# A change to a kernel

A Trainium2 kernel in raw Bass. Each change is traced through the code before it is run; then its result is given, and at the end why.

## The inputs

From the reference program:

~~~python
kernel_name = 'mk_adj_preln_d2_adj_512_bb5bd6'
~~~

The reference program's inputs, by name, type and shape:

~~~text
x: float32 [64, 256, 512]
adj: float32 [64, 256, 256]
L0_gnn_Wq_w: float32 [512, 512]
L0_gnn_Wq_b: float32 [512]
L0_gnn_Wk_w: float32 [512, 512]
L0_gnn_Wk_b: float32 [512]
L0_gnn_Wv_w: float32 [512, 512]
L0_gnn_Wv_b: float32 [512]
L1_gnn_W: float32 [512, 512]
L1_gnn_b: float32 [512]
~~~

## The kernel

This version passes the check below. Parts that the changes do not touch are left out, as marked.

~~~python
import concourse.bass as bass
from concourse import mybir
from contextlib import ExitStack
B, N, D = 64, 256, 512
P = 128
NT = N // P
DC = D // P
EPS = 1e-5
def gnn_program(nc, x, adj, wq, bq, wk, bk, wv, bv, w, b, out):
    fp32, f32r = mybir.dt.float32, mybir.dt.float32r
    ALU, ACT, AX = mybir.AluOpType, mybir.ActivationFunctionType, mybir.AxisListType
    ctx = ExitStack()
    with ctx:
        def sb(name, shape, dt=fp32):
            return ctx.enter_context(nc.sbuf_tensor(name, shape, dt))
        def sem(name):
            return ctx.enter_context(nc.semaphore(name))
        def sems(name, n=2):
            return [sem(f"{name}{k}") for k in range(n)]
        m_hi, m_lo = sb("m_hi", [P, DC, D], f32r), sb("m_lo", [P, DC, D], f32r)
        wvt_hi, wvt_lo = sb("wvt_hi", [P, DC, D], f32r), sb("wvt_lo", [P, DC, D], f32r)
        w_hi, w_lo = sb("w_hi", [P, DC, D], f32r), sb("w_lo", [P, DC, D], f32r)
# ... lines 23 to 26 left out
        ident = sb("ident", [P, P])
        eye = sb("eye", [P, NT, N])
        ones = sb("ones", [P, P])
        ones_r = sb("ones_r", [P, 2], f32r)
        minus_half = sb("minus_half", [P, NT])
        bq_col, bk_col = sb("bq_col", [P, DC]), sb("bk_col", [P, DC])
        bq_wide = sb("bq_wide", [P, DC, P])
        bv_in, b_in = sb("bv_in", [1, D]), sb("b_in", [1, D])
        x_in = sb("x_in", [P, NT, D])
        adj_in = sb("adj_in", [P, NT, N])
        h = sb("h", [P, NT, D])
        ht_hi, ht_lo = sb("ht_hi", [P, DC, N], f32r), sb("ht_lo", [P, DC, N], f32r)
        g_hi, g_lo = sb("g_hi", [P, DC, N], f32r), sb("g_lo", [P, DC, N], f32r)
        adjt = sb("adjt", [P, NT, N])
        e = sb("e", [P, NT, N])
        p = sb("p", [P, NT, N])
        p_hi, p_lo = sb("p_hi", [P, NT, N], f32r), sb("p_lo", [P, NT, N], f32r)
        v_hi, v_lo = sb("v_hi", [P, NT, D], f32r), sb("v_lo", [P, NT, D], f32r)
        xb = sb("xb", [P, NT, D])
        hat = sb("hat", [P, NT, N])
        hat_hi, hat_lo = sb("hat_hi", [P, NT, N], f32r), sb("hat_lo", [P, NT, N], f32r)
# ... lines 48 to 51 left out
        wk_in = late[:, 2:4, :].rearrange("p a (c d) -> p (a c) d", d=D)
        x1, h1, x1b, y = (late[:, k, :].rearrange("p (t d) -> p t d", t=NT) for k in range(4))
        wv_in, w_in = sb("wv_in", [P, DC, D]), sb("w_in", [P, DC, D])
        unused_a = w_in[:, 0, :].rearrange("p (t n) -> p t n", t=NT)
        unused_h = w_in[:, 1:1 + NT, :]
        st_x, st_1 = sb("st_x", [P, NT, 6]), sb("st_1", [P, NT, 6])
        mv_x, mv_1 = sb("mv_x", [P, NT, 2]), sb("mv_1", [P, NT, 2])
        ve_x, ve_1 = sb("ve_x", [P, NT]), sb("ve_1", [P, NT])
        rs_x, rs_1 = sb("rs_x", [P, NT]), sb("rs_1", [P, NT])
        sc_1 = sb("sc_1", [P, NT])
        nb_x, nb_1 = sb("nb_x", [P, NT]), sb("nb_1", [P, NT])
        vk = sb("vk", [P, NT])
        rsum, rsum1 = sb("rsum", [P, NT]), sb("rsum1", [P, NT])
        dn, d = sb("dn", [P, NT]), sb("d", [P, NT])
        d_pair = sb("d_pair", [P, NT, 2], f32r)
        rinv = sb("rinv", [P, NT])
        s_sum, sd = sb("s_sum", [P, NT]), sb("sd", [P, NT])
        ps = ctx.enter_context(nc.psum_tensor("ps", [P, 8, 512], fp32))
        G, Z, HT, V, O1, AT, SV, R, O = 0, 2, 2, 4, 4, 6, 7, 2, 6
        consts_ready, ident_ready = sem("consts_ready"), sem("ident_ready")
        ident_zero = sem("ident_zero")
        wqk_loaded, wv_loaded, w_loaded = sem("wqk_loaded"), sem("wv_loaded"), sem("w_loaded")
# ... lines 74 to 77 left out
        w_hi_ready, w_lo_ready = sem("w_hi_ready"), sem("w_lo_ready")
        bq_wide_ready, rows_done, rows_ready = sem("bq_wide_ready"), sem("rows_done"), sem("rows_ready")
        x_loaded, adj_loaded, stored = sem("x_loaded"), sem("adj_loaded"), sem("stored")
        bn_x_done, mv_x_done, ve_x_done, rs_x_done, ln_x_ready = (
            sem("bn_x_done"), sem("mv_x_done"), sem("ve_x_done"), sem("rs_x_done"), sem("ln_x_ready"))
        bn_1_done, mv_1_done, ve_1_done, rs_1_done, sc_1_done, ln_1_ready = (
            sem("bn_1_done"), sem("mv_1_done"), sem("ve_1_done"), sem("rs_1_done"), sem("sc_1_done"),
            sem("ln_1_ready"))
        h_ready = sems("h_ready")
        rsum_ready, rsum1_ready, dn_ready, d_ready = (
            sem("rsum_ready"), sem("rsum1_ready"), sem("dn_ready"), sem("d_ready"))
        d_hi_ready, d_pair_ready = sem("d_hi_ready"), sem("d_pair_ready")
        at_done, adjt_ready = sem("at_done"), sem("adjt_ready")
        ht_done, ht_hi_ready, ht_lo_ready = sems("ht_done"), sems("ht_hi_ready"), sems("ht_lo_ready")
        vk_ready = sems("vk_ready")
        g_done, g_hi_ready, g_lo_ready = sems("g_done"), sems("g_hi_ready"), sems("g_lo_ready")
        v_done, v_hi_ready, v_lo_ready = sems("v_done"), sems("v_hi_ready"), sems("v_lo_ready")
        s_done, e_ready, p_ready = sems("s_done"), sems("e_ready"), sems("p_ready")
        p_hi_ready, p_lo_ready = sems("p_hi_ready"), sems("p_lo_ready")
        r_done, rinv_ready, o_done = sem("r_done"), sem("rinv_ready"), sems("o_done")
        xb_ready, x1_ready = sem("xb_ready"), sems("x1_ready")
        hat_hi_ready, hat_ready, hat_lo_ready = sem("hat_hi_ready"), sem("hat_ready"), sem("hat_lo_ready")
        h1_ready, h1_lo_ready = sems("h1_ready"), sems("h1_lo_ready")
        z_done, z_hi_ready, z_lo_ready = sems("z_done"), sems("z_hi_ready"), sems("z_lo_ready")
        sv_done, s_sum_ready, sd_ready, x1b_ready = (
            sem("sv_done"), sem("s_sum_ready"), sem("sd_ready"), sems("x1b_ready"))
        o1_done, y_ready = sems("o1_done"), sems("y_ready")
        block = ctx.enter_context(nc.Block())
        def steps(eng, step):
            step(0, prev=False, main=False, ahead=True)
            step(1, prev=False, main=True, ahead=True)
            step(2, prev=True, main=True, ahead=True, older=False)
            with eng.Fori(3, B) as this:
                step(this, prev=True, main=True, ahead=True)
            step(B, prev=True, main=True, ahead=False)
            step(B + 1, prev=True, main=False, ahead=False)
        @block.sync
        def _(sp):
            sp.dma_start(x_in[:], x[0].rearrange("(t p) d -> p t d", p=P)).then_inc(x_loaded, 16)
            sp.dma_start(adj_in[:], adj[0].rearrange("(t p) n -> p t n", p=P)).then_inc(adj_loaded, 16)
            sp.dma_start(wv_in[:], wv.rearrange("(c p) d -> p c d", p=P)).then_inc(wv_loaded, 16)
            sp.dma_start(w_in[:], w.rearrange("(c p) d -> p c d", p=P)).then_inc(w_loaded, 16)
            adj_flat, x_flat = adj.rearrange("g n m -> (g n m)"), x.rearrange("g n d -> (g n d)")
            def step(this, prev, main, ahead, older=True):
                if main and ahead:
                    adj_next = adj_flat[bass.ds(sp.snap(this * (N * N)), N * N)]
                    x_next = x_flat[bass.ds(sp.snap(this * (N * D)), N * D)]
                    sp.wait_ge(at_done, this)
                    sp.wait_ge(rsum_ready, this)
                    sp.dma_start(adj_in[:], adj_next.rearrange("(t p n) -> p t n", p=P, n=N)).then_inc(adj_loaded, 16)
                    sp.wait_ge(h_ready[1], this)
                    sp.wait_ge(xb_ready, this)
                    sp.dma_start(x_in[:], x_next.rearrange("(t p d) -> p t d", p=P, d=D)).then_inc(x_loaded, 16)
                if prev:
                    for t in range(NT):
                        sp.wait_ge(y_ready[t], this - 1)
                        sp.dma_start(out[this - 2, t * P:(t + 1) * P, :], y[:, t, :]).then_inc(stored, 16)
            steps(sp, step)
            sp.wait_ge(stored, B * 16 * NT)
        @block.gpsimd
        def _(pool):
            pool.memset(ident[:], 0.0)
            pool.memset(eye[:], 0.0).then_inc(ident_zero, 1)
            pool.wait_ge(ident_zero, 1)
            pool.affine_select(out=ident[:], in_=ident[:], compare_op=ALU.not_equal, fill=1.0,
                               base=0, pattern=[[-1, P]], channel_multiplier=1).then_inc(ident_ready, 1)
            pool.affine_select(out=eye[:], in_=eye[:], compare_op=ALU.not_equal, fill=1.0, base=0,
                               pattern=[[P, NT], [-1, N]], channel_multiplier=1)
            pool.memset(minus_half[:], -0.5).then_inc(ident_ready, 1)
            pool.wait_ge(consts_ready, 1)
            pool.wait_ge(ident_ready, 2)
            def step(this, prev, main, ahead, older=True):
                if prev:
                    pool.wait_ge(ve_1_done, this - 1)
                    pool.tensor_tensor(rs_1[:], ve_1[:], minus_half[:], ALU.pow).then_inc(rs_1_done, 1)
                if main:
                    if prev:
                        pool.wait_ge(d_pair_ready, this - 1)
                    pool.wait_ge(rsum_ready, this)
                    pool.tensor_tensor(rsum1[:], rsum[:], ones[:, 0:NT], ALU.add).then_inc(rsum1_ready, 1)
                    pool.wait_ge(rsum1_ready, this)
                    pool.tensor_tensor(dn[:], rsum1[:], minus_half[:], ALU.pow).then_inc(dn_ready, 1)
                    if prev:
                        pool.wait_ge(x1_ready[1], this - 1)
                    else:
                        pool.wait_ge(rows_ready, 1)
                    pool.wait_ge(x_loaded, this * 16)
                    for t in range(NT):
                        last = pool.tensor_tensor(xb[:, t, :], x_in[:, t, :], bv_row[:], ALU.add)
                    last.then_inc(xb_ready, 1)
                if ahead:
                    pool.wait_ge(ve_x_done, this + 1)
                    pool.tensor_tensor(rs_x[:], ve_x[:], minus_half[:], ALU.pow).then_inc(rs_x_done, 1)
                if main:
                    pool.wait_ge(adjt_ready, this)
                    if prev:
                        pool.wait_ge(sv_done, this - 1)
                    pool.tensor_tensor(hat_hi[:], adjt[:], eye[:], ALU.add).then_inc(hat_hi_ready, 1)
                    pool.tensor_tensor(hat[:], adjt[:], eye[:], ALU.add).then_inc(hat_ready, 1)
                    pool.wait_ge(hat_ready, this)
                    pool.tensor_tensor(hat_lo[:], hat[:], hat_hi[:].bitcast(fp32), ALU.subtract).then_inc(hat_lo_ready, 1)
            steps(pool, step)
        @block.scalar
        def _(act):
# ... lines 182 to 186 left out
            act.dma_start(bk_col[:], bk.rearrange("(c p) -> p c", p=P), allow_slow_non_contiguous=True).then_inc(biases_loaded, 16)
            def split_weights():
                for c in range(DC):
                    act.wait_ge(wvt_done, c + 1)
                    act.activation(wvt_hi[:, c, :], ps[:, 4 + c, :], ACT.Copy).then_inc(wvt_hi_ready, 1)
                for c in range(DC):
                    act.wait_ge(m_done, c + 1)
                    act.activation(m_hi[:, c, :], ps[:, c, :], ACT.Copy).then_inc(m_hi_ready, 1)
                act.wait_ge(w_loaded, 16)
                act.activation(w_hi[:], w_in[:], ACT.Copy).then_inc(w_hi_ready, 1)
            def step(this, prev, main, ahead, older=True):
                if prev:
                    act.wait_ge(ln_1_ready, this - 1)
                    for t in range(NT):
                        act.activation(h1[:, t, :], x1[:, t, :], ACT.Relu, scale=sc_1[:, t:t + 1],
                                       bias=nb_1[:, t:t + 1])
                        act.activation(h1_hi[:, t, :], x1[:, t, :], ACT.Relu, scale=sc_1[:, t:t + 1],
                                       bias=nb_1[:, t:t + 1]).then_inc(h1_ready[t], 1)
                if main:
                    for j in range(2):
                        act.wait_ge(g_done[j], this)
                        for m in range(2 * j, 2 * j + 2):
                            last = act.activation(g_hi[:, m, :], ps[:, G + j, m % 2 * N:m % 2 * N + N],
                                                  ACT.Identity, bias=u_col[:, m:m + 1])
                        last.then_inc(g_hi_ready[j], 1)
                if prev:
                    for j in range(2):
                        act.wait_ge(z_done[j], this - 1)
                        act.activation(z_hi[:, 2 * j:2 * j + 2, :].rearrange("p c n -> p (c n)"),
                                       ps[:, Z + j, :], ACT.Copy).then_inc(z_hi_ready[j], 1)
                if ahead:
                    act.wait_ge(ln_x_ready, this + 1)
                    for t in range(NT):
                        act.activation(h[:, t, :], x_in[:, t, :], ACT.Relu, scale=rs_x[:, t:t + 1],
                                       bias=nb_x[:, t:t + 1]).then_inc(h_ready[t], 1)
                    act.wait_ge(adj_loaded, (this + 1) * 16)
                    if main:
                        act.wait_ge(dn_ready, this)
                    else:
                        split_weights()
                        act.wait_ge(w_lo_ready, 1)
                    for t in range(NT):
                        last = act.activation(unused_a[:, t, :], adj_in[:, t, :], ACT.Copy,
                                              accum_out=rsum[:, t:t + 1])
                    last.then_inc(rsum_ready, 1)
                if main:
                    for t in range(NT):
                        act.wait_ge(v_done[t], this)
                        act.activation(v_hi[:, t, :], ps[:, V + t, :], ACT.Copy).then_inc(v_hi_ready[t], 1)
                    for t in range(NT):
                        act.wait_ge(s_done[t], this)
                        act.wait_ge(vk_ready[t], this)
                        act.activation(e[:, t, :], ps[:, G + t, 0:N], ACT.Exp,
                                       bias=vk[:, t:t + 1]).then_inc(e_ready[t], 1)
                    for t in range(NT):
                        act.wait_ge(p_ready[t], this)
                        act.activation(p_hi[:, t, :], p[:, t, :], ACT.Copy).then_inc(p_hi_ready[t], 1)
                if ahead:
                    act.wait_ge(at_done, this + 1)
                    if main:
                        act.wait_ge(hat_ready, this)
                    act.activation(adjt[:].rearrange("p t n -> p (t n)"), ps[:, AT, :],
                                   ACT.Copy).then_inc(adjt_ready, 1)
                    for j in range(2):
                        act.wait_ge(ht_done[j], this + 1)
                        act.activation(ht_hi[:, 2 * j:2 * j + 2, :].rearrange("p c n -> p (c n)"),
                                       ps[:, HT + j, :], ACT.Copy).then_inc(ht_hi_ready[j], 1)
            steps(act, step)
        @block.vector
        def _(dve):
            dve.memset(ones[:], 1.0).then_inc(consts_ready, 1)
            dve.wait_ge(consts_ready, 1)
            dve.tensor_copy(ones_r[:], ones[:, 0:2]).then_inc(consts_ready, 1)
            dve.wait_ge(biases_loaded, 64)
            for c in range(DC):
                last = dve.tensor_scalar(bq_wide[:, c, :], ones[:], bq_col[:, c:c + 1], None, ALU.mult)
            last.then_inc(bq_wide_ready, 1)
            def split_weights():
                for c in range(DC):
                    dve.wait_ge(wvt_hi_ready, c + 1)
                    dve.tensor_tensor(wvt_lo[:, c, :], ps[:, 4 + c, :], wvt_hi[:, c, :].bitcast(fp32),
                                      ALU.subtract).then_inc(wvt_lo_ready, 1)
                for c in range(DC):
                    dve.wait_ge(m_hi_ready, c + 1)
                    dve.tensor_tensor(m_lo[:, c, :], ps[:, c, :], m_hi[:, c, :].bitcast(fp32),
                                      ALU.subtract).then_inc(m_lo_ready, 1)
                dve.wait_ge(w_hi_ready, 1)
                dve.tensor_tensor(w_lo[:], w_in[:], w_hi[:].bitcast(fp32), ALU.subtract).then_inc(w_lo_ready, 1)
                dve.wait_ge(rows_done, 1)
                dve.tensor_copy(bv_row[:], ps[:, 4, :])
                dve.tensor_copy(b_row[:], ps[:, 5, :])
                dve.tensor_copy(c_row[:], ps[:, 6, :])
                dve.tensor_copy(u_col[:], ps[:, 7, 0:DC])
                dve.tensor_copy(bb_col[:], ps[:, 7, DC:DC + 1]).then_inc(rows_ready, 1)
                dve.wait_ge(rows_ready, 1)
            def add_bias(t):
                dve.scalar_tensor_tensor(x1b[:, t, :], b_row[:], sd[:, t:t + 1], x1[:, t, :],
                                         ALU.mult, ALU.add).then_inc(x1b_ready[t], 1)
            def step(this, prev, main, ahead, older=True):
                if prev:
                    if older:
                        dve.wait_ge(y_ready[1], this - 2)
                    dve.wait_ge(dn_ready, this - 1)
                    dve.tensor_copy(d[:], dn[:]).then_inc(d_ready, 1)
                    dve.tensor_copy(d_pair[:, :, 0], dn[:]).then_inc(d_hi_ready, 1)
                    dve.wait_ge(xb_ready, this - 1)
                    dve.wait_ge(rinv_ready, this - 1)
                    for t in range(NT):
                        dve.wait_ge(o_done[t], this - 1)
                        dve.scalar_tensor_tensor(x1[:, t, :], ps[:, O + t, :], rinv[:, t:t + 1], xb[:, t, :],
                                                 ALU.mult, ALU.add).then_inc(x1_ready[t], 1)
                    for t in range(NT):
                        dve.wait_ge(x1_ready[t], this - 1)
                        last = dve.bn_stats(st_1[:, t, :], x1[:, t, :])
                    last.then_inc(bn_1_done, 1)
                    dve.wait_ge(d_hi_ready, this - 1)
                    dve.wait_ge(bn_1_done, this - 1)
                    dve.tensor_tensor(d_pair[:, :, 1], dn[:], d_pair[:, :, 0].bitcast(fp32),
                                      ALU.subtract).then_inc(d_pair_ready, 1)
                    for t in range(NT):
                        last = dve.bn_aggr(mv_1[:, t, :], st_1[:, t, :])
                    last.then_inc(mv_1_done, 1)
                    dve.wait_ge(mv_1_done, this - 1)
                    dve.tensor_scalar(ve_1[:], mv_1[:, :, 1], EPS, None, ALU.add).then_inc(ve_1_done, 1)
                    dve.wait_ge(rs_1_done, this - 1)
                    dve.tensor_tensor(sc_1[:], rs_1[:], d[:], ALU.mult).then_inc(sc_1_done, 1)
                    dve.wait_ge(sc_1_done, this - 1)
                    dve.scalar_tensor_tensor(nb_1[:], mv_1[:, :, 0], -1.0, sc_1[:], ALU.mult,
                                             ALU.mult).then_inc(ln_1_ready, 1)
                    for t in range(NT):
                        dve.wait_ge(h1_ready[t], this - 1)
                        dve.tensor_tensor(h1_lo[:, t, :], h1[:, t, :], h1_hi[:, t, :].bitcast(fp32),
                                          ALU.subtract).then_inc(h1_lo_ready[t], 1)
                if main:
                    for j in range(2):
# ... lines 322 to 327 left out
                if prev:
                    for j in range(2):
                        dve.wait_ge(z_hi_ready[j], this - 1)
                        dve.tensor_tensor(z_lo[:, 2 * j:2 * j + 2, :].rearrange("p c n -> p (c n)"),
                                          ps[:, Z + j, :],
                                          z_hi[:, 2 * j:2 * j + 2, :].rearrange("p c n -> p (c n)").bitcast(fp32),
                                          ALU.subtract).then_inc(z_lo_ready[j], 1)
                    dve.wait_ge(sv_done, this - 1)
                    dve.tensor_reduce(s_sum[:], ps[:, SV, 0:2 * NT].rearrange("p (t a) -> p t a", a=2),
                                      axis=AX.X, op=ALU.add).then_inc(s_sum_ready, 1)
                    dve.wait_ge(s_sum_ready, this - 1)
                    dve.tensor_tensor(sd[:], s_sum[:], d[:], ALU.mult).then_inc(sd_ready, 1)
                    dve.wait_ge(sd_ready, this - 1)
                    add_bias(0)
                    if not ahead:
                        add_bias(1)
                if ahead:
# ... lines 345 to 354 left out
                    dve.wait_ge(mv_x_done, this + 1)
                    dve.tensor_scalar(ve_x[:], mv_x[:, :, 1], EPS, None, ALU.add).then_inc(ve_x_done, 1)
                    dve.wait_ge(rs_x_done, this + 1)
                    dve.scalar_tensor_tensor(nb_x[:], mv_x[:, :, 0], -1.0, rs_x[:], ALU.mult,
                                             ALU.mult).then_inc(ln_x_ready, 1)
                    if not main:
                        split_weights()
                if main:
                    for t in range(NT):
                        dve.wait_ge(v_hi_ready[t], this)
                        dve.tensor_tensor(v_lo[:, t, :], ps[:, V + t, :], v_hi[:, t, :].bitcast(fp32),
                                          ALU.subtract).then_inc(v_lo_ready[t], 1)
                    dve.wait_ge(adjt_ready, this)
                    for t in range(NT):
                        dve.wait_ge(e_ready[t], this)
                        dve.tensor_tensor(p[:, t, :], e[:, t, :], adjt[:, t, :], ALU.mult).then_inc(p_ready[t], 1)
                if ahead:
                    for t in range(NT):
                        dve.wait_ge(h_ready[t], this + 1)
                        dve.tensor_tensor_reduce(out=unused_h[:, t, :], in0=h[:, t, :], in1=c_row[:], scale=1.0,
                                                 scalar=bb_col[:, 0:1], op0=ALU.mult, op1=ALU.add,
                                                 accum_out=vk[:, t:t + 1]).then_inc(vk_ready[t], 1)
                if main:
                    for t in range(NT):
                        dve.wait_ge(p_hi_ready[t], this)
                        dve.tensor_tensor(p_lo[:, t, :], p[:, t, :], p_hi[:, t, :].bitcast(fp32),
                                          ALU.subtract).then_inc(p_lo_ready[t], 1)
                if ahead:
                    for j in range(2):
                        dve.wait_ge(ht_hi_ready[j], this + 1)
                        dve.tensor_tensor(ht_lo[:, 2 * j:2 * j + 2, :].rearrange("p c n -> p (c n)"),
                                          ps[:, HT + j, :],
                                          ht_hi[:, 2 * j:2 * j + 2, :].rearrange("p c n -> p (c n)").bitcast(fp32),
                                          ALU.subtract).then_inc(ht_lo_ready[j], 1)
                if prev:
                    if older:
                        dve.wait_ge(stored, (this - 2) * (16 * NT))
                    for t in range(NT):
                        dve.wait_ge(o1_done[t], this - 1)
                        dve.wait_ge(x1b_ready[t], this - 1)
                        dve.scalar_tensor_tensor(y[:, t, :], ps[:, O1 + t, :], d[:, t:t + 1], x1b[:, t, :],
                                                 ALU.mult, ALU.add).then_inc(y_ready[t], 1)
                if main:
                    dve.wait_ge(r_done, this)
                    dve.reciprocal(rinv[:], ps[:, R, 0:2 * NT:2]).then_inc(rinv_ready, 1)
            steps(dve, step)
        @block.tensor
        def _(pe):
            def product(dst, pairs, cols):
                n = 0
                for stationary, moving in pairs:
                    for c in range(cols):
                        last = pe.matmul(dst, stationary(c), moving(c), start=(n == 0),
                                         stop=(n == len(pairs) * cols - 1))
                        n += 1
                return last
            def weights():
                pe.wait_ge(wv_loaded, 16)
                for c in range(DC):
# ... lines 414 to 420 left out
                pe.wait_ge(biases_loaded, 64)
                pe.wait_ge(consts_ready, 1)
                pe.wait_ge(bq_wide_ready, 1)
                pe.wait_ge(wvt_lo_ready, DC)
# ... lines 425 to 434 left out
            def step(this, prev, main, ahead, older=True):
                if main:
                    pe.wait_ge(ht_lo_ready[0], this)
                    pe.wait_ge(ht_lo_ready[1], this)
                    for m in range(DC):
                        cols = slice(m * P, (m + 1) * P)
# ... lines 441 to 443 left out
                                        (lambda c: m_lo[:, c, cols], lambda c: ht_hi[:, c, :])], DC)
                        if m % 2:
                            last.then_inc(g_done[m // 2], 1)
                if prev:
                    pe.wait_ge(hat_lo_ready, this - 1)
                    pe.wait_ge(h1_lo_ready[0], this - 1)
                    pe.wait_ge(h1_lo_ready[1], this - 1)
                    for m in range(DC):
# ... lines 452 to 455 left out
                                        (lambda c: h1_lo[:, c, cols], lambda c: hat_hi[:, c, :])], NT)
                        if m % 2:
                            last.then_inc(z_done[m // 2], 1)
                    pe.wait_ge(d_pair_ready, this - 1)
                    for t in range(NT):
                        cols = slice(t * P, (t + 1) * P)
                        last = product(ps[:, SV, 2 * t:2 * t + 2],
                                       [(lambda c: hat_hi[:, c, cols], lambda c: d_pair[:, c, :]),
                                        (lambda c: hat_lo[:, c, cols], lambda c: d_pair[:, c, :])], NT)
                    last.then_inc(sv_done, 1)
                if main:
                    for t in range(NT):
                        cols = slice(t * P, (t + 1) * P)
                        product(ps[:, V + t, :],
                                [(lambda c: ht_hi[:, c, cols], lambda c: wvt_hi[:, c, :]),
                                 (lambda c: ht_hi[:, c, cols], lambda c: wvt_lo[:, c, :]),
                                 (lambda c: ht_lo[:, c, cols], lambda c: wvt_hi[:, c, :])],
                                DC).then_inc(v_done[t], 1)
                    pe.wait_ge(g_lo_ready[0], this)
                    pe.wait_ge(g_lo_ready[1], this)
                    for t in range(NT):
# ... lines 477 to 482 left out
                if ahead:
                    if not main:
                        pe.wait_ge(ident_ready, 1)
                        weights()
                    pe.wait_ge(adj_loaded, (this + 1) * 16)
                    for k in range(NT):
                        for q in range(NT):
# ... lines 490 to 503 left out
                if prev:
                    pe.wait_ge(w_lo_ready, 1)
                    pe.wait_ge(z_lo_ready[0], this - 1)
                    pe.wait_ge(z_lo_ready[1], this - 1)
                    for t in range(NT):
                        if main:
                            pe.wait_ge(v_lo_ready[t], this)
                        cols = slice(t * P, (t + 1) * P)
                        product(ps[:, O1 + t, :],
# ... lines 513 to 516 left out
                if main:
                    pe.wait_ge(p_lo_ready[0], this)
                    pe.wait_ge(p_lo_ready[1], this)
                    pe.wait_ge(consts_ready, 2)
                    if ahead:
                        pe.wait_ge(ht_lo_ready[0], this + 1)
                    for t in range(NT):
                        cols = slice(t * P, (t + 1) * P)
                        last = product(ps[:, R, 2 * t:2 * t + 2],
                                       [(lambda c: p_hi[:, c, cols], lambda c: ones_r[:]),
                                        (lambda c: p_lo[:, c, cols], lambda c: ones_r[:])], NT)
                    last.then_inc(r_done, 1)
                    pe.wait_ge(v_lo_ready[0], this)
                    pe.wait_ge(v_lo_ready[1], this)
                    if ahead:
                        pe.wait_ge(adjt_ready, this + 1)
                    if prev:
                        pe.wait_ge(s_sum_ready, this - 1)
                    for t in range(NT):
                        cols = slice(t * P, (t + 1) * P)
                        product(ps[:, O + t, :],
                                [(lambda c: p_hi[:, c, cols], lambda c: v_hi[:, c, :]),
                                 (lambda c: p_hi[:, c, cols], lambda c: v_lo[:, c, :]),
                                 (lambda c: p_lo[:, c, cols], lambda c: v_hi[:, c, :])],
                                NT).then_inc(o_done[t], 1)
            steps(pe, step)
_INS = ["x", "adj", "L0_gnn_Wq_w", "L0_gnn_Wq_b", "L0_gnn_Wk_w", "L0_gnn_Wk_b", "L0_gnn_Wv_w", "L0_gnn_Wv_b",
        "L1_gnn_W", "L1_gnn_b"]
def kernel(**inputs):
# ... lines 546 to 551 left out
    for name in _INS:
        a = _np.ascontiguousarray(inputs[name])
        arrays[f"in_{name}_dram"] = a
        args.append(nc.dram_tensor(f"in_{name}_dram", a.shape, _mybir.dt.from_np(a.dtype), kind="ExternalInput").ap())
    out = nc.dram_tensor("out_dram", (B, N, D), _mybir.dt.float32, kind="ExternalOutput").ap()
# ... lines 557 to 560 left out
~~~

## The check

Each version is built for the chip and then run in the instruction-level simulator with its race detector on. The run must end, and the outputs must be finite and agree with the reference within bounds. A version can fail by a data race, a semaphore race, a deadlock, NaN or inf, wrong values, a read of memory that it has not written, or a refusal by the build. The simulator fills memory that was never written with NaN and refuses most reads of bytes that still belong to an earlier tile.

## Change 1, to the kernel above

~~~diff
--- before.py
+++ after.py
@@ -5,6 +5,7 @@
 P = 128
 NT = N // P
 DC = D // P
+HD = D // 2
 EPS = 1e-5
 def gnn_program(nc, x, adj, wq, bq, wk, bk, wv, bv, w, b, out):
     fp32, f32r = mybir.dt.float32, mybir.dt.float32r
@@ -27,7 +28,6 @@
         ident = sb("ident", [P, P])
         eye = sb("eye", [P, NT, N])
         ones = sb("ones", [P, P])
-        ones_r = sb("ones_r", [P, 2], f32r)
         minus_half = sb("minus_half", [P, NT])
         bq_col, bk_col = sb("bq_col", [P, DC]), sb("bk_col", [P, DC])
         bq_wide = sb("bq_wide", [P, DC, P])
@@ -41,7 +41,7 @@
         e = sb("e", [P, NT, N])
         p = sb("p", [P, NT, N])
         p_hi, p_lo = sb("p_hi", [P, NT, N], f32r), sb("p_lo", [P, NT, N], f32r)
-        v_hi, v_lo = sb("v_hi", [P, NT, D], f32r), sb("v_lo", [P, NT, D], f32r)
+        v_hi, v_lo = sb("v_hi", [P, NT, 2, HD + 2], f32r), sb("v_lo", [P, NT, 2, HD + 2], f32r)
         xb = sb("xb", [P, NT, D])
         hat = sb("hat", [P, NT, N])
         hat_hi, hat_lo = sb("hat_hi", [P, NT, N], f32r), sb("hat_lo", [P, NT, N], f32r)
@@ -52,8 +52,9 @@
         wk_in = late[:, 2:4, :].rearrange("p a (c d) -> p (a c) d", d=D)
         x1, h1, x1b, y = (late[:, k, :].rearrange("p (t d) -> p t d", t=NT) for k in range(4))
         wv_in, w_in = sb("wv_in", [P, DC, D]), sb("w_in", [P, DC, D])
-        unused_a = w_in[:, 0, :].rearrange("p (t n) -> p t n", t=NT)
+        adj_kept = w_in[:, 0, :].rearrange("p (t n) -> p t n", t=NT)
         unused_h = w_in[:, 1:1 + NT, :]
+        unused_a = w_in[:, 3, :].rearrange("p (t n) -> p t n", t=NT)
         st_x, st_1 = sb("st_x", [P, NT, 6]), sb("st_1", [P, NT, 6])
         mv_x, mv_1 = sb("mv_x", [P, NT, 2]), sb("mv_1", [P, NT, 2])
         ve_x, ve_1 = sb("ve_x", [P, NT]), sb("ve_1", [P, NT])
@@ -63,11 +64,11 @@
         vk = sb("vk", [P, NT])
         rsum, rsum1 = sb("rsum", [P, NT]), sb("rsum1", [P, NT])
         dn, d = sb("dn", [P, NT]), sb("d", [P, NT])
-        d_pair = sb("d_pair", [P, NT, 2], f32r)
         rinv = sb("rinv", [P, NT])
         s_sum, sd = sb("s_sum", [P, NT]), sb("sd", [P, NT])
         ps = ctx.enter_context(nc.psum_tensor("ps", [P, 8, 512], fp32))
-        G, Z, HT, V, O1, AT, SV, R, O = 0, 2, 2, 4, 4, 6, 7, 2, 6
+        G, Z, HT, V, O1, AT, DR = 0, 2, 2, 4, 4, 6, 7
+        O = (6, 2)
         consts_ready, ident_ready = sem("consts_ready"), sem("ident_ready")
         ident_zero = sem("ident_zero")
         wqk_loaded, wv_loaded, w_loaded = sem("wqk_loaded"), sem("wv_loaded"), sem("w_loaded")
@@ -86,7 +87,6 @@
         h_ready = sems("h_ready")
         rsum_ready, rsum1_ready, dn_ready, d_ready = (
             sem("rsum_ready"), sem("rsum1_ready"), sem("dn_ready"), sem("d_ready"))
-        d_hi_ready, d_pair_ready = sem("d_hi_ready"), sem("d_pair_ready")
         at_done, adjt_ready = sem("at_done"), sem("adjt_ready")
         ht_done, ht_hi_ready, ht_lo_ready = sems("ht_done"), sems("ht_hi_ready"), sems("ht_lo_ready")
         vk_ready = sems("vk_ready")
@@ -94,15 +94,17 @@
         v_done, v_hi_ready, v_lo_ready = sems("v_done"), sems("v_hi_ready"), sems("v_lo_ready")
         s_done, e_ready, p_ready = sems("s_done"), sems("e_ready"), sems("p_ready")
         p_hi_ready, p_lo_ready = sems("p_hi_ready"), sems("p_lo_ready")
-        r_done, rinv_ready, o_done = sem("r_done"), sem("rinv_ready"), sems("o_done")
+        rinv_ready, o_done = sems("rinv_ready"), sems("o_done")
         xb_ready, x1_ready = sem("xb_ready"), sems("x1_ready")
         hat_hi_ready, hat_ready, hat_lo_ready = sem("hat_hi_ready"), sem("hat_ready"), sem("hat_lo_ready")
         h1_ready, h1_lo_ready = sems("h1_ready"), sems("h1_lo_ready")
         z_done, z_hi_ready, z_lo_ready = sems("z_done"), sems("z_hi_ready"), sems("z_lo_ready")
-        sv_done, s_sum_ready, sd_ready, x1b_ready = (
-            sem("sv_done"), sem("s_sum_ready"), sem("sd_ready"), sems("x1b_ready"))
+        dr_done, s_sum_ready, sd_ready, x1b_ready = (
+            sem("dr_done"), sem("s_sum_ready"), sem("sd_ready"), sems("x1b_ready"))
         o1_done, y_ready = sems("o1_done"), sems("y_ready")
         block = ctx.enter_context(nc.Block())
+        def halves(row):
+            return row.rearrange("p (a n) -> p a n", a=2)
         def steps(eng, step):
             step(0, prev=False, main=False, ahead=True)
             step(1, prev=False, main=True, ahead=True)
@@ -152,7 +154,7 @@
                     pool.tensor_tensor(rs_1[:], ve_1[:], minus_half[:], ALU.pow).then_inc(rs_1_done, 1)
                 if main:
                     if prev:
-                        pool.wait_ge(d_pair_ready, this - 1)
+                        pool.wait_ge(d_ready, this - 1)
                     pool.wait_ge(rsum_ready, this)
                     pool.tensor_tensor(rsum1[:], rsum[:], ones[:, 0:NT], ALU.add).then_inc(rsum1_ready, 1)
                     pool.wait_ge(rsum1_ready, this)
@@ -171,7 +173,7 @@
                 if main:
                     pool.wait_ge(adjt_ready, this)
                     if prev:
-                        pool.wait_ge(sv_done, this - 1)
+                        pool.wait_ge(z_done[1], this - 1)
                     pool.tensor_tensor(hat_hi[:], adjt[:], eye[:], ALU.add).then_inc(hat_hi_ready, 1)
                     pool.tensor_tensor(hat[:], adjt[:], eye[:], ALU.add).then_inc(hat_ready, 1)
                     pool.wait_ge(hat_ready, this)
@@ -219,20 +221,13 @@
                     for t in range(NT):
                         act.activation(h[:, t, :], x_in[:, t, :], ACT.Relu, scale=rs_x[:, t:t + 1],
                                        bias=nb_x[:, t:t + 1]).then_inc(h_ready[t], 1)
-                    act.wait_ge(adj_loaded, (this + 1) * 16)
-                    if main:
-                        act.wait_ge(dn_ready, this)
-                    else:
+                    if not main:
                         split_weights()
-                        act.wait_ge(w_lo_ready, 1)
-                    for t in range(NT):
-                        last = act.activation(unused_a[:, t, :], adj_in[:, t, :], ACT.Copy,
-                                              accum_out=rsum[:, t:t + 1])
-                    last.then_inc(rsum_ready, 1)
                 if main:
                     for t in range(NT):
                         act.wait_ge(v_done[t], this)
-                        act.activation(v_hi[:, t, :], ps[:, V + t, :], ACT.Copy).then_inc(v_hi_ready[t], 1)
+                        act.activation(v_hi[:, t, :, 0:HD], halves(ps[:, V + t, :]),
+                                       ACT.Copy).then_inc(v_hi_ready[t], 1)
                     for t in range(NT):
                         act.wait_ge(s_done[t], this)
                         act.wait_ge(vk_ready[t], this)
@@ -251,12 +246,23 @@
                         act.wait_ge(ht_done[j], this + 1)
                         act.activation(ht_hi[:, 2 * j:2 * j + 2, :].rearrange("p c n -> p (c n)"),
                                        ps[:, HT + j, :], ACT.Copy).then_inc(ht_hi_ready[j], 1)
+                    act.wait_ge(adj_loaded, (this + 1) * 16)
+                    if main:
+                        act.wait_ge(sd_ready, this)
+                    else:
+                        act.wait_ge(w_lo_ready, 1)
+                    for t in range(NT):
+                        last = act.activation(adj_kept[:, t, :], adj_in[:, t, :], ACT.Copy,
+                                              accum_out=rsum[:, t:t + 1])
+                    last.then_inc(rsum_ready, 1)
             steps(act, step)
         @block.vector
         def _(dve):
             dve.memset(ones[:], 1.0).then_inc(consts_ready, 1)
             dve.wait_ge(consts_ready, 1)
-            dve.tensor_copy(ones_r[:], ones[:, 0:2]).then_inc(consts_ready, 1)
+            dve.tensor_copy(v_hi[:, :, 0, HD:HD + 2], ones[:, 0:2 * NT].rearrange("p (t a) -> p t a", t=NT))
+            dve.tensor_scalar(v_lo[:, :, 0, HD:HD + 2], ones[:, 0:2 * NT].rearrange("p (t a) -> p t a", t=NT),
+                              0.0, None, ALU.mult).then_inc(consts_ready, 1)
             dve.wait_ge(biases_loaded, 64)
             for c in range(DC):
                 last = dve.tensor_scalar(bq_wide[:, c, :], ones[:], bq_col[:, c:c + 1], None, ALU.mult)
@@ -284,30 +290,28 @@
                                          ALU.mult, ALU.add).then_inc(x1b_ready[t], 1)
             def step(this, prev, main, ahead, older=True):
                 if prev:
+                    dve.wait_ge(xb_ready, this - 1)
+                    for t in range(NT):
+                        dve.wait_ge(o_done[t], this - 1)
+                        dve.reciprocal(rinv[:, t:t + 1], ps[:, O[t], HD:HD + 1]).then_inc(rinv_ready[t], 1)
+                        dve.wait_ge(rinv_ready[t], this - 1)
+                        dve.scalar_tensor_tensor(halves(x1[:, t, :]), ps[:, O[t]:O[t] + 2, 0:HD], rinv[:, t:t + 1],
+                                                 halves(xb[:, t, :]), ALU.mult, ALU.add).then_inc(x1_ready[t], 1)
+                    for t in range(NT):
+                        dve.wait_ge(x1_ready[t], this - 1)
+                        last = dve.bn_stats(st_1[:, t, :], x1[:, t, :])
+                    last.then_inc(bn_1_done, 1)
                     if older:
                         dve.wait_ge(y_ready[1], this - 2)
                     dve.wait_ge(dn_ready, this - 1)
+                    dve.wait_ge(bn_1_done, this - 1)
                     dve.tensor_copy(d[:], dn[:]).then_inc(d_ready, 1)
-                    dve.tensor_copy(d_pair[:, :, 0], dn[:]).then_inc(d_hi_ready, 1)
-                    dve.wait_ge(xb_ready, this - 1)
-                    dve.wait_ge(rinv_ready, this - 1)
-                    for t in range(NT):
-                        dve.wait_ge(o_done[t], this - 1)
-                        dve.scalar_tensor_tensor(x1[:, t, :], ps[:, O + t, :], rinv[:, t:t + 1], xb[:, t, :],
-                                                 ALU.mult, ALU.add).then_inc(x1_ready[t], 1)
-                    for t in range(NT):
-                        dve.wait_ge(x1_ready[t], this - 1)
-                        last = dve.bn_stats(st_1[:, t, :], x1[:, t, :])
-                    last.then_inc(bn_1_done, 1)
-                    dve.wait_ge(d_hi_ready, this - 1)
-                    dve.wait_ge(bn_1_done, this - 1)
-                    dve.tensor_tensor(d_pair[:, :, 1], dn[:], d_pair[:, :, 0].bitcast(fp32),
-                                      ALU.subtract).then_inc(d_pair_ready, 1)
                     for t in range(NT):
                         last = dve.bn_aggr(mv_1[:, t, :], st_1[:, t, :])
                     last.then_inc(mv_1_done, 1)
                     dve.wait_ge(mv_1_done, this - 1)
                     dve.tensor_scalar(ve_1[:], mv_1[:, :, 1], EPS, None, ALU.add).then_inc(ve_1_done, 1)
+                    dve.wait_ge(d_ready, this - 1)
                     dve.wait_ge(rs_1_done, this - 1)
                     dve.tensor_tensor(sc_1[:], rs_1[:], d[:], ALU.mult).then_inc(sc_1_done, 1)
                     dve.wait_ge(sc_1_done, this - 1)
@@ -332,12 +336,6 @@
                                           ps[:, Z + j, :],
                                           z_hi[:, 2 * j:2 * j + 2, :].rearrange("p c n -> p (c n)").bitcast(fp32),
                                           ALU.subtract).then_inc(z_lo_ready[j], 1)
-                    dve.wait_ge(sv_done, this - 1)
-                    dve.tensor_reduce(s_sum[:], ps[:, SV, 0:2 * NT].rearrange("p (t a) -> p t a", a=2),
-                                      axis=AX.X, op=ALU.add).then_inc(s_sum_ready, 1)
-                    dve.wait_ge(s_sum_ready, this - 1)
-                    dve.tensor_tensor(sd[:], s_sum[:], d[:], ALU.mult).then_inc(sd_ready, 1)
-                    dve.wait_ge(sd_ready, this - 1)
                     add_bias(0)
                     if not ahead:
                         add_bias(1)
@@ -362,8 +360,18 @@
                 if main:
                     for t in range(NT):
                         dve.wait_ge(v_hi_ready[t], this)
-                        dve.tensor_tensor(v_lo[:, t, :], ps[:, V + t, :], v_hi[:, t, :].bitcast(fp32),
-                                          ALU.subtract).then_inc(v_lo_ready[t], 1)
+                        dve.tensor_tensor(v_lo[:, t, :, 0:HD], halves(ps[:, V + t, :]),
+                                          v_hi[:, t, :, 0:HD].bitcast(fp32), ALU.subtract).then_inc(v_lo_ready[t], 1)
+                    dve.wait_ge(dr_done, this)
+                    if prev:
+                        dve.wait_ge(x1b_ready[1], this - 1)
+                    for t in range(NT):
+                        last = dve.tensor_tensor_reduce(
+                            out=unused_a[:, t, :], in0=adj_kept[:, t, :], in1=ps[:, DR, 0:N], scale=1.0,
+                            scalar=dn[:, t:t + 1], op0=ALU.mult, op1=ALU.add, accum_out=s_sum[:, t:t + 1])
+                    last.then_inc(s_sum_ready, 1)
+                    dve.wait_ge(s_sum_ready, this)
+                    dve.tensor_tensor(sd[:], s_sum[:], dn[:], ALU.mult).then_inc(sd_ready, 1)
                     dve.wait_ge(adjt_ready, this)
                     for t in range(NT):
                         dve.wait_ge(e_ready[t], this)
@@ -394,9 +402,6 @@
                         dve.wait_ge(x1b_ready[t], this - 1)
                         dve.scalar_tensor_tensor(y[:, t, :], ps[:, O1 + t, :], d[:, t:t + 1], x1b[:, t, :],
                                                  ALU.mult, ALU.add).then_inc(y_ready[t], 1)
-                if main:
-                    dve.wait_ge(r_done, this)
-                    dve.reciprocal(rinv[:], ps[:, R, 0:2 * NT:2]).then_inc(rinv_ready, 1)
             steps(dve, step)
         @block.tensor
         def _(pe):
@@ -444,6 +449,16 @@
                                         (lambda c: m_lo[:, c, cols], lambda c: ht_hi[:, c, :])], DC)
                         if m % 2:
                             last.then_inc(g_done[m // 2], 1)
+                if main:
+                    for t in range(NT):
+                        if prev and older:
+                            pe.wait_ge(y_ready[t], this - 2)
+                        cols = slice(t * P, (t + 1) * P)
+                        product(ps[:, V + t, :],
+                                [(lambda c: ht_hi[:, c, cols], lambda c: wvt_hi[:, c, :]),
+                                 (lambda c: ht_hi[:, c, cols], lambda c: wvt_lo[:, c, :]),
+                                 (lambda c: ht_lo[:, c, cols], lambda c: wvt_hi[:, c, :])],
+                                DC).then_inc(v_done[t], 1)
                 if prev:
                     pe.wait_ge(hat_lo_ready, this - 1)
                     pe.wait_ge(h1_lo_ready[0], this - 1)
@@ -456,21 +471,13 @@
                                         (lambda c: h1_lo[:, c, cols], lambda c: hat_hi[:, c, :])], NT)
                         if m % 2:
                             last.then_inc(z_done[m // 2], 1)
-                    pe.wait_ge(d_pair_ready, this - 1)
-                    for t in range(NT):
-                        cols = slice(t * P, (t + 1) * P)
-                        last = product(ps[:, SV, 2 * t:2 * t + 2],
-                                       [(lambda c: hat_hi[:, c, cols], lambda c: d_pair[:, c, :]),
-                                        (lambda c: hat_lo[:, c, cols], lambda c: d_pair[:, c, :])], NT)
-                    last.then_inc(sv_done, 1)
-                if main:
-                    for t in range(NT):
-                        cols = slice(t * P, (t + 1) * P)
-                        product(ps[:, V + t, :],
-                                [(lambda c: ht_hi[:, c, cols], lambda c: wvt_hi[:, c, :]),
-                                 (lambda c: ht_hi[:, c, cols], lambda c: wvt_lo[:, c, :]),
-                                 (lambda c: ht_lo[:, c, cols], lambda c: wvt_hi[:, c, :])],
-                                DC).then_inc(v_done[t], 1)
+                if main:
+                    pe.wait_ge(dn_ready, this)
+                    if prev:
+                        pe.wait_ge(x1_ready[0], this - 1)
+                    for t in range(NT):
+                        last = pe.transpose(ps[:, DR, t * P:(t + 1) * P], dn[:, t:t + 1].to_broadcast([P, P]), ident[:])
+                    last.then_inc(dr_done, 1)
                     pe.wait_ge(g_lo_ready[0], this)
                     pe.wait_ge(g_lo_ready[1], this)
                     for t in range(NT):
@@ -518,27 +525,21 @@
                     pe.wait_ge(p_lo_ready[0], this)
                     pe.wait_ge(p_lo_ready[1], this)
                     pe.wait_ge(consts_ready, 2)
-                    if ahead:
-                        pe.wait_ge(ht_lo_ready[0], this + 1)
-                    for t in range(NT):
-                        cols = slice(t * P, (t + 1) * P)
-                        last = product(ps[:, R, 2 * t:2 * t + 2],
-                                       [(lambda c: p_hi[:, c, cols], lambda c: ones_r[:]),
-                                        (lambda c: p_lo[:, c, cols], lambda c: ones_r[:])], NT)
-                    last.then_inc(r_done, 1)
                     pe.wait_ge(v_lo_ready[0], this)
                     pe.wait_ge(v_lo_ready[1], this)
+                    pe.wait_ge(s_sum_ready, this)
                     if ahead:
                         pe.wait_ge(adjt_ready, this + 1)
-                    if prev:
-                        pe.wait_ge(s_sum_ready, this - 1)
+                        pe.wait_ge(ht_lo_ready[0], this + 1)
+                        pe.wait_ge(ht_lo_ready[1], this + 1)
                     for t in range(NT):
                         cols = slice(t * P, (t + 1) * P)
-                        product(ps[:, O + t, :],
-                                [(lambda c: p_hi[:, c, cols], lambda c: v_hi[:, c, :]),
-                                 (lambda c: p_hi[:, c, cols], lambda c: v_lo[:, c, :]),
-                                 (lambda c: p_lo[:, c, cols], lambda c: v_hi[:, c, :])],
-                                NT).then_inc(o_done[t], 1)
+                        for a, width in enumerate((HD + 2, HD)):
+                            last = product(ps[:, O[t] + a, 0:width],
+                                           [(lambda c: p_hi[:, c, cols], lambda c: v_hi[:, c, a, 0:width]),
+                                            (lambda c: p_hi[:, c, cols], lambda c: v_lo[:, c, a, 0:width]),
+                                            (lambda c: p_lo[:, c, cols], lambda c: v_hi[:, c, a, 0:width])], NT)
+                        last.then_inc(o_done[t], 1)
             steps(pe, step)
 _INS = ["x", "adj", "L0_gnn_Wq_w", "L0_gnn_Wq_b", "L0_gnn_Wk_w", "L0_gnn_Wk_b", "L0_gnn_Wv_w", "L0_gnn_Wv_b",
         "L1_gnn_W", "L1_gnn_b"]
~~~

### Trace

1. Hunks in order.
- `HD = 256`. `ones_r` and `d_pair` go. `v_hi`, `v_lo` become `[P, 2, 2, 258]`.
- `w_in` is cut into `adj_kept` (row 0), `unused_h` (rows 1, 2) and `unused_a` (row 3).
- Banks: `DR = 7`, `O = (6, 2)`; SV and R go.
- Semaphores: `rinv_ready` becomes a pair and `dr_done` is new; `d_hi_ready`, `d_pair_ready`, `sv_done`, `r_done` go.
- Pool waits on `d_ready` and `z_done[1]` instead of `d_pair_ready` and `sv_done`.
- ACT: the row-sum block moves to the step's end and waits on `sd_ready`; `v_hi` is written in halves.
- DVE: constant tails for `v_hi`/`v_lo`; reciprocal per t inside the x1 loop; d copy later; s_sum from `adj_kept` and DR; the old sv block and the rinv block go.
- PE: V moves before Z; SV and R products go; DR transposes are new; O becomes two products per t.

2. Space. Each v tensor grows from 4096 to 4128 bytes, +64 in all, less 8 and 16 for the removed tensors. The printed tensors sum to about 146 KB, so a net 40 bytes does not matter.

3. Tails. `v_hi[:, :, 0, HD:HD + 2]` gets ones and `v_lo`'s tail gets 1·0 = 0. `consts_ready` still ends at 2: memset 1, `tensor_scalar` 1. The copy in between has no increment, but VectorE is a strict FIFO and the later op carries it. PE has `pe.wait_ge(consts_ready, 2)` before O. Does anything overwrite the tails? ACT and DVE write only `0:HD`. Column 256 of the a=0 product is p_hi·1 + p_hi·0 + p_lo·1, the row sum of p. Half a=1 never reads its two unwritten columns, since its width is 256. No NaN from here.

4. Shapes. `halves(ps[:, V + t, :])` is [128, 2, 256], as is `v_hi[:, t, :, 0:HD]`. `ps[:, O[t]:O[t] + 2, 0:HD]` is [128, 2, 256] over two banks, matching `halves(xb)` and `halves(x1)`. The Trainium skill, under advanced engine details, allows one instruction to read several PSUM banks. Each matmul output (258 or 256 fp32) stays in one bank, and each opens with `start` on its own bank. The lambdas over `a` and `width` are called at once, so no late binding.

5. Banks over PE step `this`: G 0,1; V 4,5; Z 2,3; DR 7; S in 0,1; AT 6; HT 2,3; O1 4,5; O 6,7 then 2,3.
- V against the older O1 (graph this-2): `pe.wait_ge(y_ready[t], this - 2)`. At this=3 it asks for 1, made by DVE step 2. At this=2 no O1 came before. At this=1, banks 4 and 5 held the bias rows; G's `ht_lo_ready` follows those DVE copies.
- O1 against V: `v_lo_ready[t]` for `this`, after ACT's read, since v_lo waits on `v_hi_ready`.
- Z in 2,3 against O[1] of the last step: `h1_lo_ready` follows `x1_ready[1]`.
- DR in 7 against O[0]+1: `pe.wait_ge(x1_ready[0], this - 1)`. AT in 6 is behind the same wait.
- O[0] in 6,7: `adjt_ready` this+1 frees 6, and `s_sum_ready` this frees 7. O[1] in 2,3: both `ht_lo_ready` for this+1. At this=B no HT or AT is ahead, and Z's last readers are covered by O1's `z_lo_ready`.
- DVE reads 6,7 for t=0 while PE writes 2,3 for t=1: separate banks.
HT's own guard against the Z readers is in lines left out (part of kernel step); Z and HT keep banks and order.

6. DR values. `dn[:, t:t + 1].to_broadcast([P, P])` holds dn[j] along row j; transposed, every partition holds dn[j] at column j. Columns t·128+j give all 256 degrees. The reduce is dn[i] + Σ adj[i, j]·dn[j]: `vk` uses `scalar=` as the start value in the same way. The old product of (adjᵀ + eye) with d gives the same sum. Then sd = s·dn, as before. Is the operand legal? It is an SBUF fp32 read with dim 0 intact and a later step of 0. The Trainium skill does not say whether a zero step in a transpose is refused; it leaves some risk.

7. `adj_kept`. First write: ACT step 0 after `w_lo_ready` 1, so neither reader of w_in remains. Is the DVE read ordered after it? `rsum_ready` 1 → Pool rsum1, dn → `dn_ready` 1 → PE → `dr_done` 1 → DVE. The next write (ACT end of step 1) waits `sd_ready` 1, after s_sum. rsum's overwrite is behind the same chain, since sd follows Pool's read. `unused_a` is first written by DVE after it waited `w_hi_ready` and issued `w_lo`; its own `rows_ready` wait covers that op's completion.

8. dn now has more readers: PE transposes, reduce, sd, d copy. Pool's next write waits `d_ready` this-1. That copy comes on DVE after sd of step this-1, which came after `dr_done`. All four are covered.

9. The wait `dve.wait_ge(sd_ready, this - 1)` before `add_bias(0)` is removed. The skill's VectorE page warns that a DRAIN does not make a same-engine read-after-write safe, so another wait is needed. sd of graph this-1 is written in step this-1, before p. DVE later waits `p_hi_ready`, which ACT raises only after `p_ready`; p completes behind sd. `o_done` at the head of step `this` also follows that chain. Thus sd is seen. Overwriting sd: `dve.wait_ge(x1b_ready[1], this - 1)` precedes the reduce. `add_bias(1)` is printed for not ahead; with ahead it must sit in lines left out, above v_lo, as no printed line up to y issues it.

10. x1 is now written before the `y_ready[1]` wait. Old x1 readers: ACT h1, seen through `h1_ready`; bn_stats through `bn_1_done`; add_bias through `x1b_ready`, waited before y in the previous step. rinv: written, waited on `rinv_ready[t]`, read; its old reader was seen through `x1_ready`. The d copy still waits `y_ready[1]` this-2 before replacing d, and sc_1 waits `d_ready`.

11. hat: the only PE reader now is Z, so `z_done[1]` (m=3, the last one) frees all three. v_hi: ACT writes after `v_done` this, behind the O of step this-1 on in-order matmuls.

12. Deadlock? Could ACT's end block wait on something behind itself? `sd_ready` this needs `dr_done` this, needs `dn_ready` this, needs `rsum_ready` this, raised at ACT's end of step this-1. At this=1 that is step 0, gated by `w_lo_ready`. PE reaches DR after Z, needing `h1_lo` (this-1), whose `rs_1_done` is Pool's first act of the step and `d_ready` is issued earlier on DVE. SP loads adj for this+1 after `rsum_ready` this, also from step this-1. At this=B: no ACT end block, and `sd_ready` B is simply raised. At B+1, DVE uses `o_done` = B and x1b with sd of B. No cycle is seen.

13. Removed names in unseen lines (kernel, step, weights) cannot be judged. Weighed up: banks, values and progress close. The riskiest new access is O[0]+1 over DR in bank 7, closed by `pe.wait_ge(s_sum_ready, this)`; next is the zero-step transpose operand. The forecast is a pass.

Verdict before the run: it passes the check (chance of passing: 82 in 100).

### Result

The version passed the check.

## Why change 1 passed

A near version failed with a data race:

~~~text
PsumBankConflict: PSUM bank conflict (core 0): PE WRITE(ps) and the earlier DVE READ(ps) both use PSUM bank 4, partitions 0-31, and nothing orders them: the earlier instruction is DVE instruction #106 and engine PE is only synchronized with DVE instructions through #105.
[cut]
~~~

From that version to this one:

~~~diff
--- before.py
+++ after.py
@@ -452,4 +452,6 @@
                 if main:
                     for t in range(NT):
+                        if prev and older:
+                            pe.wait_ge(y_ready[t], this - 2)
                         cols = slice(t * P, (t + 1) * P)
                         product(ps[:, V + t, :],
~~~

The easiest place to break was the V product, which now runs before Z. V and O1 share banks (`V, O1 = 4, 4`). DVE reads `ps[:, O1 + t, :]` for `y` near the end of its step, after the `ht_lo` writes.

In the passing kernel before the change, V came after Z, and Z waited for `h1_lo_ready[...]` at `this - 1`. DVE produces that after the older `y`. Ahead of the moved V, the printed waits are only G's `ht_lo_ready` at `this`, and DVE raises those before that `y`. The added `pe.wait_ge(y_ready[t], this - 2)` restores the order.

The near version lacks only this wait. Its message names a PE write against an earlier DVE read in bank 4, with PE synchronized through DVE instruction #105 while the reader is #106. Likely #106 is the `y` read for t=0, and #105 the second `ht_lo` write.

The rule is in the message: two engines on one PSUM bank must be ordered. The Trainium skill's PSUM page says the same per bank and quadrant, with wrong data or an error on the chip. The simulator pass settles nothing about the chip.

The trace in hindsight. Step 5 decided it: it quoted `pe.wait_ge(y_ready[t], this - 2)` and counted the value 1 at `this` = 3 correctly. Step 13 ranked bank 7 as riskiest, but the near run broke at bank 4.

Step 2 is false: "The printed tensors sum to about 146 KB". The printed declarations give about 130,400 bytes per partition; 146 KB needs `late`, whose declaration is left out. The net growth of 40 bytes is right.

Step 9 rested on left-out lines for `add_bias(1)` when `ahead` holds, and step 5 left HT's guard open there. The pass settles, for this simulator run, the zero-step transpose operand of step 6, those two places and the removed names of step 13.

To carry over. When a matmul group is moved earlier on its queue, list the waits it used to stand behind and check that the last reader of its PSUM banks is still covered by one that now precedes it.
